# A change to a kernel

A Trainium2 kernel in raw Bass. Each change is traced through the code before it is run; then its result is given, and at the end why.

## The inputs

The reference program's inputs, by name, type and shape:

~~~text
L0_attn_src: float32 [4, 1024, 128]
L0_attn_ln1_g: float32 [128]
L0_attn_ln1_b: float32 [128]
L0_attn_ln2_g: float32 [128]
L0_attn_ln2_b: float32 [128]
L0_attn_W1: float32 [128, 512]
L0_attn_b1: float32 [512]
L0_attn_W2: float32 [512, 128]
L0_attn_b2: float32 [128]
L0_ffn_gate_w: float32 [8, 128]
L0_ffn_w1: float32 [8, 512, 128]
L0_ffn_b1: float32 [8, 512]
L0_ffn_w2: float32 [8, 128, 512]
L0_ffn_b2: float32 [8, 128]
L0_ffn_sw1: float32 [512, 128]
L0_ffn_sb1: float32 [512]
L0_ffn_sw2: float32 [128, 512]
L0_ffn_sb2: float32 [128]
L0_c: float32 [4, 128]
L0_wmod: float32 [128, 768]
~~~

## The kernel

This version passes the check below. Parts that the changes do not touch are left out, as marked.

~~~python
from contextlib import ExitStack
import concourse.bass as bass
from concourse import mybir
F32 = mybir.dt.float32
F16 = mybir.dt.float16
U8 = mybir.dt.uint8
BF16 = mybir.dt.bfloat16
I32 = mybir.dt.int32
ALU = mybir.AluOpType
ACT = mybir.ActivationFunctionType
AX = mybir.AxisListType
P = 128
D = 128
F = 512
B = 4
S = 1024
NT = 32
NU = 8
NX = 9
EPS = 1e-5
BIG = -1e9
TOKS = 256
CAP = NT * P + TOKS
ROW = D + 2
NTL = 2 * NT * P // TOKS + 7
SHARED = NX - 1
NSC = 16
NSTG = 2
NR, NY, NG, NM = 6, 4, 3, 14
NW = (NTL + 7) // 8
FIRST, ALIAS, COUNTS, EXPERTS = -22, 67, 83, 86
LATE = {3: dict(h2_T=57, gate=58, route_a=59, route_x=59, route_b=60, route_p=61, route_c=62, dispatch=62),
# ... lines 33 to 35 left out
        6: dict(ln3_a=70, ln3_n=71, ln3_b=72, ln4_a=72, ln4_n=73, ln4_b=74, payload=74, h2_T=75, gate=76, route_a=76,
                route_x=77, route_b=77, route_p=78, route_c=79, dispatch=79),
        7: dict(ln2_a=67, ln2_n=68, ln2_b=69, x1_T=69, x1_lo=70, ff_1=70, ff_1b=71, ff_r=71, ff_rb=72, ff_2=72,
                ln3_a=73, ln3_n=74, ln3_b=75, ln4_a=75, ln4_n=76, ln4_b=77, payload=77, h2_T=78, gate=79, route_a=79,
                route_x=80, route_b=80, route_p=81, route_c=82, dispatch=82)}
SHARED_AT = [67, 68, 71, 73, 74, 75, 76, 77, 78, 79, 80, 81, 82, 83, 84, 85]
def steps(at, period=8, count=NU, late=None, later=0):
    out = {}
    for u in range(count):
        k = LATE[u][late] + later if late in LATE.get(u, ()) else at + period * u
        out.setdefault(k, []).append(u)
    return out
VALUES, MAX_A, MAX_B, MAX_C = (steps(k, 4, 16) for k in (-5, -2, -2, -1))
KEYS = {-15: [0], -14: [1], -13: [2], **{4 * n - 8: [n] for n in range(3, 16)}}
PAIRS = steps(-1, 2, NT)
AHEAD = 6
MASKS = {-14: 0, -11: 1, -1: 2}
LN1_A, LN1_N, LN1_B, LN1_C, LN1_D = (
    {k + (8 * u if u > 1 else u): [u] for u in range(NU)} for k in (-22, -19, -18, -16, -15))
RESIDUAL = steps(9)
LN2_A, LN2_N, LN2_B = steps(12, late="ln2_a"), steps(13, late="ln2_n"), steps(14, late="ln2_b")
X1_T, X1_LO = steps(15, late="x1_T"), steps(16, late="x1_lo")
FF_1, FF_1B = steps(17, late="ff_1"), steps(19, late="ff_1b")
FF_R, FF_RB = steps(18, late="ff_r"), steps(20, late="ff_rb")
FF_2 = steps(21, late="ff_2")
LN3_A, LN3_N, LN3_B = steps(23, late="ln3_a"), steps(25, late="ln3_n"), steps(26, late="ln3_b")
LN4_A, LN4_N, LN4_B = steps(27, late="ln4_a"), steps(29, late="ln4_n"), steps(30, late="ln4_b")
PAYLOAD, H2_T = steps(32, late="payload"), steps(34, late="h2_T")
GATE, ROUTE_A, ROUTE_X = steps(35, late="gate"), steps(36, late="route_a"), steps(37, late="route_x")
ROUTE_B, ROUTE_P, ROUTE_C = steps(38, late="route_b"), steps(39, late="route_p"), steps(40, late="route_c")
DISPATCH = [steps(41 + t, late="dispatch", later=t) for t in range(4)]
ATT_A, ATT_B = steps(3, 2, NT), steps(4, 2, NT)
LOAD, SPLIT = steps(-8, 2, 2 + 2 * NX), steps(-6, 2, 2 + 2 * NX)
MODULATE, GATES = {-12: [0], -1: [1, 2]}, steps(3, 16, B)
NSH = 2 * NU
NQ = NSH + NTL
TILE = {SHARED_AT[q] if q < NSH else EXPERTS + q - NSH: q for q in range(NQ + 3)}
LAST = max(TILE)
def adaln_block_kernel(nc, src, c_t, wmod, ln1_g, ln1_b, ln2_g, ln2_b, aw1, ab1, aw2, ab2,
                       gate_t, w1_t, b1_t, w2_t, b2_r, out):
    ctx = ExitStack()
    with ctx:
        def sb(name, shape, dt=F32, stack=ctx):
            return stack.enter_context(nc.sbuf_tensor(name, shape, dt))
        def sem(name):
            return ctx.enter_context(nc.semaphore(name))
        V, A, T, G, Y = nc.vector, nc.scalar, nc.tensor, nc.gpsimd, nc.sync
        X = sb("X", [P, NT, D])
        H = sb("H", [P, NT, D])
        MOD = sb("MOD", [P, B, 7, D])
        SA, CA1, GA, SB, CB1, GB, BA = range(7)
        rows = sb("rows", [P, 4, D])
        w1h = sb("w1h", [P, NX, F], F16)
        w1l = sb("w1l", [P, NX, F], F16)
        w2c = sb("w2c", [P, NX, 4, 2, D], F16)
        a1h = sb("a1h", [P, F], F16)
        a1l = sb("a1l", [P, F], F16)
# ... lines 93 to 99 left out
        b2s = sb("b2s", [P, NX + 1, D], F16)
        ones2 = sb("ones2", [P, P], F16)
        nidx = sb("nidx", [2, 1])
        stg = sb("stg", [P, NSTG, F])
        ident = sb("ident", [P, P])
        id16 = sb("id16", [P, P], F16)
        own = sb("own", [64, 64], F16)
        far = sb("far", [64, P], F16)
        edge = sb("edge", [P, 2, P], BF16)
# ... lines 109 to 113 left out
        PAY = sb("PAY", [P, 2, 4, 2, ROW], I32)
        RT = sb("RT", [P, 2, 4, 5, 8])
        OO = sb("OO", [P, 2, 2, 4, 8])
        MB = sb("MB", [P, 2, 4, 8], BF16)
        gs = sb("gs", [P, 2, 4, 4])
        gs8 = sb("gs8", [P, 2, 8])
        SLF = sb("SLF", [P, 2, 2, 4])
        SL = sb("SL", [P, 2, 2, 4], I32)
        CAR = sb("CAR", [P, 8])
        CARB = sb("CARB", [P, 8], BF16)
        TOK = sb("TOK", [P, NT, 2], I32)
        codes = sb("codes", [P, 8])
        eoff = sb("eoff", [P, 8])
        lower = sb("lower", [P, P], BF16)
        onesb = sb("onesb", [P, P], BF16)
        onesr = sb("onesr", [32, P], F16)
# ... lines 130 to 134 left out
        ps = [ctx.enter_context(nc.psum_tensor(f"ps{i}", [P, 512], F32)) for i in range(8)]
        SM, ST, VO = ps[0:2], ps[2:4], ps[4]
        MISC = [*ps[5:8], VO, *SM, *ST]
# ... lines 138 to 148 left out
        PT = sb("PT", [P, 2, 2, F], F32, att)
        OS = sb("OS", [P, 2, 2, 2, 64], F32, att)
# ... lines 151 to 155 left out
        VW = sb("VW", [P, 2, 2, 2, D], F32, att)
        VP = sb("VP", [P, 2, 2, 8, 48], F32, att)
        hTh = sb("hTh", [P, 2, F], F16, att)
        hTl = sb("hTl", [P, 2, F], F16, att)
        QB = sb("QB", [P, 3, 8, 4, 2, 64], F16, att)
        KS = sb("KS", [P, 3, 2, 8, 256], F16, att)
# ... lines 162 to 166 left out
        tri = sb("tri", [1, 8, 8])
# ... lines 168 to 174 left out
        EID = sb("EID", [1, NW], I32)
# ... lines 176 to 178 left out
        RWI = sb("RWI", [1, 8 * NW], I32)
        padi = sb("padi", [1, 8], I32)
        padf = sb("padf", [1, 8])
        base = sb("base", [1, 8])
        PADR = sb("PADR", [P, 2, ROW], I32)
        XM = sb("XM", [P, NTL, 2, 2], I32)
# ... lines 185 to 188 left out
        ysb = sb("ysb", [P, NY, 2, D])
        YB = sb("YB", [P, NT, D])
        keys_d = nc.dram_tensor("scr_keys", (3, 8, 2, 8, B * S), F16, kind="Internal").ap()
        queries_d = nc.dram_tensor("scr_queries", (16, 3, 8, 2, 8, 256), F16, kind="Internal").ap()
        values_d = nc.dram_tensor("scr_values", (B * S, D), F32, kind="Internal").ap()
        rows_d = nc.dram_tensor("scr_rows", (8 * CAP + TOKS, ROW), I32, kind="Internal").ap()
        back_d = nc.dram_tensor("scr_back", (2 * NT * P, D), F32, kind="Internal").ap()
        d_x = [sem(f"d_x{u}") for u in range(NU)]
        d_ct, d_wm, d_rows, d_small = sem("d_ct"), sem("d_wm"), sem("d_rows"), sem("d_small")
        d_stg = [sem(f"d_stg{i}") for i in range(NSTG)]
        d_hT = sem("d_hT")
        d_hq = [sem(f"d_hq{i}") for i in range(2)]
        d_kept, d_ones = sem("d_kept"), sem("d_ones")
        d_keys = [sem(f"d_keys{i}") for i in range(3)]
        d_values = [sem(f"d_values{i}") for i in range(2)]
        d_max = sem("d_max")
        d_sent = [sem(f"d_sent{i}") for i in range(2)]
        d_pads, d_out = sem("d_pads"), sem("d_out")
        d_xt = [sem(f"d_xt{i}") for i in range(NR)]
        d_xm = [sem(f"d_xm{i}") for i in range(NM)]
        d_y = [sem(f"d_y{i}") for i in range(NY)]
        d_back = [sem(f"d_back{u}") for u in range(NU)]
        c_made = sem("c_made")
        MADE = {name: n + 1 for n, name in enumerate(
            "half onesr id own far onesb edge nidx vp id16 ones lower tok codes gt iota tri padr".split())}
        m_full = [sem(f"m_full{i}") for i in range(8)]
        m_free = [sem(f"m_free{i}") for i in range(8)]
        s_sm, s_st, s_vo = sem("s_sm"), sem("s_st"), sem("s_vo")
        a_sig, a_b2, a_hi, a_split, a_exp, a_vp, a_os, a_pay, a_ex = (
            sem(f"a_{n}") for n in "sig b2 hi split exp vp os pay ex".split())
        a_norm = [sem(f"a_norm{i}") for i in range(4)]
        s_dve = sem("s_dve")
        v_sig, v_silu, v_edge, v_b2, v_zero, v_own, v_mod, v_gate, v_max, v_nm, v_rest, v_res = (
            sem(f"v_{n}") for n in "sig silu edge b2 zero own mod gate max nm rest res".split())
        v_lm, v_mb, v_slots, v_car, v_pad, v_eid, v_rwi, v_xT, v_g, v_y, v_out, v_x2 = (
            sem(f"v_{n}") for n in "lm mb slots car pad eid rwi xT g y out x2".split())
        v_seed = [sem(f"v_seed{i}") for i in range(4)]
        v_scaled = [sem(f"v_scaled{i}") for i in range(4)]
        v_shifted = [sem(f"v_shifted{i}") for i in range(4)]
        s_pool = sem("s_pool")
        p_split, p_xb, p_att, p_rest, p_tok, p_zero = (
            sem(f"p_{n}") for n in "split xb att rest tok zero".split())
        p_rstd = [sem(f"p_rstd{i}") for i in range(4)]
        p_shifted = [sem(f"p_shifted{i}") for i in range(4)]
        def sent_back(u, c):
            first = NT * P * c + F * u
            return back_d[first:first + F, :].rearrange("(p t) d -> p t d", t=4)
        def bc(v):
            return v.unsqueeze(1).broadcast_to([P, 4, D])
        def unit(t, u):
            return t[:, 4 * u:4 * u + 4, :]
        pieces = [(aw1, a1h[:], a1l[:]), (aw2.rearrange("(j p) d -> p j d", p=P), a2h[:], a2l[:])]
        for e in range(NX):
            pieces.append((w1_t[:, e * F:(e + 1) * F], w1h[:, e, :], w1l[:, e, :]))
            pieces.append((w2_t[:, e * F:(e + 1) * F].rearrange("p (j d) -> p j d", d=D),
                           w2c[:, e, :, 0, :], w2c[:, e, :, 1, :]))
        def staged(n):
            s = stg[:, n % NSTG, :]
            return s.rearrange("p (j d) -> p j d", d=D) if len(pieces[n][1].shape) == 3 else s
        bank_of = {}
        def bank(*use):
            return MISC[bank_of[use][0]]
        def full(*use):
            i, before = bank_of[use]
            return m_full[i], before + 1
        def freed(*use):
            i, before = bank_of[use]
            return m_free[i], before + 1
        def frees(*use):
            return m_free[bank_of[use][0]]
        def first_half(n):
            return n % 4 == 0
        def last_half(n):
            return n % 4 == 3
        def stored(n):
            return n // 2 + (2 if n % 2 and not last_half(n) else 1)
        def values_landed(n):
            return 16 * sum(3 if first_half(i) or last_half(i) else 2 for i in range(n % 2, n + 1, 2))
        def shifted(u):
            return (v_shifted[0], u + 1) if u < 2 else (p_shifted[0], u - 1)
        def norm_on_scalar(u):
            return u < NU - 2
        wflat1 = [w[:].rearrange("p e f -> p (e f)").bitcast(U8) for w in (w1h, w1l)]
        w2f = w2c[:].rearrange("p e j h d -> p (e j h d)").bitcast(U8)
        b2f = b2s[:].rearrange("p e d -> p (e d)").bitcast(U8)
        b1f = b1c[:].rearrange("p e j -> p (e j)")
        def turned(u):
            return unit(H, u).rearrange("p t d -> p (t d)").bitcast(F16).rearrange("p (h n) -> p h n", h=2)
        LAG = dict(first=0, rest=1, second=2, send=3)
        def tile_of(step, part):
            q = TILE.get(step, -1) - LAG[part]
            return q if 0 <= q < NQ else None
        def tensor_program():
            ring = [0, 1, 2]
            used = [0] * 8
            def hold(i, use):
                bank_of[use] = i, used[i]
                if used[i]:
                    T.wait_ge(m_free[i], used[i])
                used[i] += 1
                return MISC[i]
            def take(*use):
                ring.append(ring.pop(0))
                return hold(ring[-1], use)
            def fill(ins, *use):
                ins.then_inc(m_full[bank_of[use][0]], 1)
            def window(k):
                n, c = k // 4, k % 4
                return lambda rows, g: KS[0:rows, n % 3, c % 2, g, P * (c // 2):P * (c // 2) + P]
            def queries(k):
                n, c = k // 4, k % 4
                return lambda rows, g: QB[0:rows, n % 3, g, c].rearrange("p h q -> p (h q)")
            def beyond(k):
                return {0: 0, 15: 1}.get(k % 16)
# ... lines 303 to 333 left out
            def smax(k):
                n, c = k // 4, k % 4
                keys, query, v = window(k), queries(k), beyond(k)
                if k == 0:
                    T.wait_ge(c_made, MADE["edge"])
                if c == 0:
                    if n < 3:
# ... lines 341 to 353 left out
            def transposed(name, u, view):
                bk = take(name, u)
                for j in range(4):
                    t = T.transpose(bk[:, 128 * j:128 * j + 128], view[:, j, :], ident[:])
                fill(t, name, u)
            def layer1(name, u, j, w1, xhi, xlo):
                bk = take(name, u, j)
                cs = slice(128 * j, 128 * j + 128)
                T.matmul(bk[:], w1[0][:, cs], xhi, start=True, stop=False)
                T.matmul(bk[:], w1[0][:, cs], xlo, start=False, stop=False)
                fill(T.matmul(bk[:], w1[1][:, cs], xhi, start=False, stop=True), name, u, j)
            def layer2(name, u, rh, rl, w2, brow):
                bk = take(name, u)
                for t in range(4):
                    o = bk[:, 128 * t:128 * t + 128]
                    for j in range(4):
                        lh = rh[:, j, 128 * t:128 * t + 128]
                        ll = rl[:, j, 128 * t:128 * t + 128]
                        T.matmul(o, lh, w2[0][:, j, :], start=(j == 0), stop=False)
                        T.matmul(o, lh, w2[1][:, j, :], start=False, stop=False)
                        T.matmul(o, ll, w2[0][:, j, :], start=False, stop=False)
                    t = T.matmul(o, ones2[:], b2s[:, brow, :], start=False, stop=True)
                fill(t, name, u)
            def modulate(b):
                for hlf in range(2):
                    bk = take("mod", b, hlf)
                    if b == 0 and hlf == 0:
                        T.wait_ge(v_silu, 1)
                        T.wait_ge(d_wm, 16)
                    fill(T.matmul(bk[:, 0:384], sBc[:, b, :], wm[:, 384 * hlf:384 * hlf + 384], start=True, stop=True),
                         "mod", b, hlf)
            words = {}
            columns = {}
            def first_layer(q, xhi, xlo, weights):
                for half in range(2):
                    bk = hold(4 + 2 * (q % 2) + half, ("first", q, half))
                    for jj in range(2):
                        o = bk[:, TOKS * jj:TOKS * jj + TOKS]
                        wh, wl = weights(2 * half + jj)
                        T.matmul(o, wh, xhi, start=True, stop=False)
                        T.matmul(o, wh, xlo, start=False, stop=False)
                        t = T.matmul(o, wl, xhi, start=False, stop=True)
                    fill(t, "first", q, half)
            def second_layer(q, weights, bias):
                bk = take("second", q)
                T.wait_ge(v_g, 2 * q + 2)
# ... lines 400 to 409 left out
            def shared_first(q):
                u, cs = q // 2, slice(TOKS * (q % 2), TOKS * (q % 2) + TOKS)
                if q == 0:
                    T.wait_ge(p_split, len(pieces))
                T.wait_ge(*freed("h2T", u))
                first_layer(q, turned(u)[:, 0, cs], turned(u)[:, 1, cs],
                            lambda j: (w1h[:, SHARED, P * j:P * j + P], w1l[:, SHARED, P * j:P * j + P]))
            def shared_second(q):
                second_layer(q, lambda j: (w2c[:, SHARED, j, 0], w2c[:, SHARED, j, 1]), b2s[:, SHARED, :])
            def expert_first(q):
                i = q - NSH
                if i == 0:
                    T.wait_ge(v_eid, 1)
                if i % 8 == 0:
                    words[i // 8] = T.value_load(EID[0:1, i // 8:i // 8 + 1], min_val=0, max_val=2 ** 24 - 1)
                e = columns[i] = T.snap(((words[i // 8] >> 3 * (i % 8)) & 7) * 2 * F)
                T.wait_ge(d_xt[i % NR], 16 * (i // NR + 1))
                first_layer(q, xT[:, i % NR, 0, :], xT[:, i % NR, 1, :],
                            lambda j: [w[:, 256 * j:][:, bass.ds(e, 256)].bitcast(F16) for w in wflat1])
            def expert_second(q):
                e = T.snap(columns.pop(q - NSH) * 2)
                second_layer(q, lambda j: [w2f[:, 4 * D * j + 2 * D * hl:][:, bass.ds(e, 2 * D)].bitcast(F16)
                                           for hl in range(2)], b2f[:, bass.ds(e >> 3, 2 * D)].bitcast(F16))
            for k in range(FIRST, LAST + 1):
# ... lines 434 to 439 left out
                for n in MAX_B.get(k, ()):
                    bk = take("nm", n)
                    if n == 0:
                        T.wait_ge(c_made, MADE["id16"])
                    T.wait_ge(v_nm, n + 1)
                    fill(T.transpose(bk[0:32, 0:64].bitcast(F16), nm[:].rearrange("p g c -> p (g c)"), id16[:]), "nm", n)
                if 0 <= k + AHEAD < 64:
                    smax(k + AHEAD)
                for u in GATE.get(k, ()):
                    bk = take("gate", u)
                    if u == 0:
                        T.wait_ge(c_made, MADE["gt"])
                    T.wait_ge(*freed("h2T", u))
                    for t in range(4):
                        o = bk[:, 8 * t:8 * t + 8]
# ... lines 455 to 463 left out
                for u in LN1_C.get(k, ()):
                    if u == 0:
                        T.wait_ge(c_made, MADE["id"])
                    T.wait_ge(*shifted(u))
                    transposed("hT", u, unit(H, u))
# ... lines 469 to 474 left out
                for u in FF_1.get(k, ()):
                    if u == 0:
                        T.wait_ge(p_split, 2)
                    T.wait_ge(*freed("x1T", u))
                    for j in range(2):
                        layer1("ff1", u, j, (a1h, a1l), xh[:], xl[:])
# ... lines 481 to 483 left out
                for u in FF_2.get(k, ()):
                    if u == 0:
                        T.wait_ge(v_b2, 1)
                        T.wait_ge(c_made, MADE["ones"])
                    if u < 6:
                        T.wait_ge(v_rest, 2 * u + 2)
# ... lines 490 to 500 left out
                for u in ROUTE_P.get(k, ()):
                    s = u % 2
                    bk = take("rank", u)
                    if u == 0:
                        T.wait_ge(c_made, MADE["lower"])
                        T.wait_ge(c_made, MADE["onesb"])
                    T.wait_ge(v_mb, u + 1)
                    T.wait_ge(v_car, u + 1)
# ... lines 509 to 529 left out
                q = tile_of(k, "first")
                if q is not None:
                    shared_first(q) if q < NSH else expert_first(q)
        def scalar_program():
            def high(name, u, hi):
                A.wait_ge(*full(name, u))
                A.activation(hi, bank(name, u)[:], ACT.Copy).then_inc(a_hi, 1)
                hi_count[name, u] = len(hi_count) + 1
            def normalise(ln, slot, u, o, view):
                A.wait_ge(p_rstd[ln], u + 1)
                for i in range(4):
                    z = A.activation(o[:, i, :], view[:, i, :], ACT.Identity, scale=vn[:, slot, i, 1:2],
                                     bias=nmean[:, slot, i:i + 1])
                z.then_inc(a_norm[ln], 1)
            def hidden1(name, u, j, rh, r, func, bias):
                A.wait_ge(*full(name, u, j))
                A.activation(r[:, j % 2, :], bank(name, u, j)[:], func, bias=bias[:, j:j + 1])
                A.activation(rh[:, j, :], bank(name, u, j)[:], func, bias=bias[:, j:j + 1]).then_inc(frees(name, u, j), 1)
            def ff_act(u, j):
                if u and j == 0:
                    A.wait_ge(*full("ff2", u - 1))
                if 4 * u + j >= 2:
                    w = 4 * u + j - 2
                    wu, wj = w // 4, w % 4
                    if wu < 6 and wj % 2:
                        A.wait_ge(p_rest, 2 * wu + wj // 2 + 1)
                    else:
                        A.wait_ge(v_rest, 2 * wu + wj // 2 + 1 if wu < 6 else 12 + 4 * (wu - 6) + wj + 1)
                hidden1("ff1", u, j, rh0, r32, ACT.Relu, ab1c)
            words = {}
            def gelus(q):
# ... lines 561 to 567 left out
                for half in range(2):
                    if q >= NG:
                        A.wait_ge(v_g, 2 * (q - NG) + half + 1)
                    A.wait_ge(*full("first", q, half))
                    for jj in range(2):
                        j = 2 * half + jj
                        bias = b1f[:, j:][:, bass.ds(e, 1)] if i >= 0 else b1c[:, SHARED, j:j + 1]
                        z = A.activation(g32[:, q % NG, TOKS * j:TOKS * j + TOKS],
                                         bank("first", q, half)[:, TOKS * jj:TOKS * jj + TOKS], ACT.Gelu, bias=bias)
                    z.then_inc(frees("first", q, half), 1)
            A.dma_start(ct[:], c_t).then_inc(d_ct, 16)
            for k in range(FIRST, LAST + 1):
# ... lines 580 to 585 left out
                if 1 <= k <= 64:
# ... lines 587 to 590 left out
                    A.activation(OS[:, (n // 2) % 2, :, n % 2, :],
                                 VO[:, 0:P].rearrange("p (r q) -> p r q", r=2), ACT.Copy).then_inc(a_os, 1)
                for n in SPLIT.get(k, ()):
                    A.wait_ge(d_stg[n % NSTG], 16 * (n // NSTG + 1))
                    A.activation(pieces[n][1], staged(n), ACT.Copy).then_inc(a_split, 1)
# ... lines 596 to 600 left out
                    A.activation(b2hi[:], b2row[:], ACT.Copy).then_inc(a_b2, 1)
                for m in PAIRS.get(k, ()):
                    n = m // 2
                    if m == 0:
                        A.wait_ge(c_made, MADE["vp"])
                    A.wait_ge(d_values[n % 2], values_landed(n))
                    if m >= 2:
                        A.wait_ge(s_vo, 2 * m - 2)
                    for w in range(2):
                        z = A.activation(VP[:, m % 2, w].rearrange("p i (a x) -> p i a x", a=3)[:, :, 0:3:2, 0:8],
                                         VW[:, n % 2, w, m % 2].rearrange("p (a i x) -> p i a x", a=2, x=8), ACT.Copy)
                    z.then_inc(a_vp, 1)
                for u in LN1_C.get(k, ()):
                    if u >= 2:
                        A.wait_ge(d_hT, 48 * (u - 1))
                        for i in range(2):
                            A.wait_ge(d_hq[i], 48 * (u - 1))
                    high("hT", u, hTh[:, u % 2, :])
                for u in X1_T.get(k, ()):
                    if u:
                        A.wait_ge(*full("ff1", u - 1, 3))
                    high("x1T", u, xh[:])
                for u in FF_1.get(k, ()):
                    for j in range(2):
                        ff_act(u, j)
                for u in FF_1B.get(k, ()):
                    for j in range(2, 4):
                        ff_act(u, j)
                for u in H2_T.get(k, ()):
# ... lines 630 to 656 left out
                q = tile_of(k, "first")
# ... lines 658 to 663 left out
        def vector_program():
            count = 0
            def did(ins):
                nonlocal count
                count += 1
                ins.then_inc(s_dve, 1)
                return count
            def stats(ln, slot, view):
                for i in range(4):
                    z = V.bn_stats(st6[:, slot, i, :], view[:, i, :])
                V.wait_ge(s_dve, did(z))
                for i in range(4):
                    z = V.bn_aggr(mv[:, slot, i, :], st6[:, slot, i, :])
                V.wait_ge(s_dve, did(z))
                V.tensor_scalar(vn[:, slot, :, 0], mv[:, slot, :, 1], EPS, None, ALU.add).then_inc(v_seed[ln], 1)
            def normalise(ln, slot, u, o, view):
                V.wait_ge(p_rstd[ln], u + 1)
                for i in range(4):
                    z = V.tensor_scalar(o[:, i, :], view[:, i, :], vn[:, slot, i, 1:2], nmean[:, slot, i:i + 1],
                                        ALU.mult, ALU.add)
                normed[ln, u] = did(z)
            def scaled(ln, u, view, scale):
                if (ln, u) in normed:
                    V.wait_ge(s_dve, normed[ln, u])
                else:
                    V.wait_ge(a_norm[ln], u + 1)
                return V.tensor_tensor(view, view, scale, ALU.mult)
            def low(name, u, hi, lo):
                V.wait_ge(a_hi, hi_count[name, u])
                V.tensor_tensor(lo, bank(name, u)[:], hi, ALU.subtract).then_inc(frees(name, u), 1)
            def rest(u, j):
                V.wait_ge(*freed("ff1", u, j))
                V.tensor_tensor(rl0[:, j, :], r32[:, j % 2, :], rh0[:, j, :], ALU.subtract).then_inc(v_rest, 1)
            def tile_rest(q):
                if q >= NG:
                    V.wait_ge(*full("second", q - NG))
                for half in range(2):
                    cs = slice(2 * TOKS * half, 2 * TOKS * half + 2 * TOKS)
                    V.wait_ge(*freed("first", q, half))
                    V.wait_ge(s_dve, did(V.tensor_copy(gh[:, q % NG, cs], g32[:, q % NG, cs])))
                    V.tensor_tensor(gl[:, q % NG, cs], g32[:, q % NG, cs], gh[:, q % NG, cs],
                                    ALU.subtract).then_inc(v_g, 1)
            def tile_send(q):
# ... lines 707 to 709 left out
                if i < 0:
# ... lines 711 to 715 left out
                    x = X[:, 4 * u + 2 * (q % 2):4 * u + 2 * (q % 2) + 2, :]
                    V.wait_ge(*freed("second", q))
                    V.tensor_tensor(x, x, tg[:, q % 2], ALU.add).then_inc(v_res, 1)
                else:
# ... lines 720 to 734 left out
            for k in range(FIRST, LAST + 1):
# ... lines 736 to 759 left out
                for u in LN3_A.get(k, ()):
                    Hu = unit(H, u)
                    V.wait_ge(*full("ff2", u))
                    V.tensor_tensor(Hu, bank("ff2", u)[:].rearrange("p (t d) -> p t d", d=D), Hu, ALU.add).then_inc(
                        frees("ff2", u), 1)
                    V.wait_ge(*freed("ff2", u))
                    stats(2, u, Hu)
                for u in ROUTE_A.get(k, ()):
# ... lines 768 to 770 left out
                    V.tensor_copy(lg, bank("gate", u)[:, 0:32].rearrange("p (t e) -> p t e", e=8)).then_inc(
                        frees("gate", u), 1)
                    V.wait_ge(*freed("gate", u))
                    V.wait_ge(s_dve, did(V.tensor_reduce(gs[:, s, 0, :], lg, AX.X, ALU.max)))
                    V.tensor_tensor(ex, lg, gs[:, s, 0, :].unsqueeze(2).broadcast_to(wide), ALU.subtract).then_inc(v_lm, 1)
                for u in ROUTE_C.get(k, ()):
# ... lines 777 to 779 left out
                    V.tensor_tensor(pos, bank("rank", u)[:, 0:32].rearrange("p (t e) -> p t e", e=8),
                                    eoff[:].unsqueeze(1).broadcast_to(wide), ALU.add).then_inc(frees("rank", u), 1)
                    V.wait_ge(*freed("rank", u))
                    V.wait_ge(s_dve, did(V.tensor_tensor(OO[:, s], OO[:, s], pos.unsqueeze(1).broadcast_to([P, 2, 4, 8]),
                                                         ALU.mult)))
# ... lines 785 to 800 left out
                if k == COUNTS:
                    V.wait_ge(*full("counts"))
                    V.wait_ge(c_made, MADE["iota"])
                    V.wait_ge(c_made, MADE["tri"])
                    V.tensor_copy(cnt[:], bank("counts")[:, 0:8]).then_inc(frees("counts"), 1)
                    V.wait_ge(*freed("counts"))
                    V.wait_ge(s_dve, did(V.tensor_tensor(padf[:], cnt[0:1], base[0:1], ALU.add)))
                    V.tensor_copy(padi[:], padf[:]).then_inc(v_pad, 1)
# ... lines 809 to 811 left out
                    V.wait_ge(s_dve, did(V.tensor_reduce(nti[:], t32[:], AX.X, ALU.add)))
                    V.wait_ge(s_dve, did(V.tensor_tensor(t64[:], tri[:], nti[0:1].unsqueeze(1).broadcast_to([1, 8, 8]),
                                                         ALU.mult)))
                    V.wait_ge(s_dve, did(V.tensor_reduce(inc[:], t64[:], AX.X, ALU.add)))
# ... lines 816 to 867 left out
                for u in ROUTE_B.get(k, ()):
# ... lines 869 to 873 left out
                    if u == 0:
                        V.wait_ge(c_made, MADE["codes"])
                    if u >= 2:
                        V.wait_ge(d_sent[u % 2], 128 * (u // 2))
# ... lines 878 to 892 left out
                    V.wait_ge(v_mb, u + 1)
                for b in ([0] if k == -20 else [n + 1 for n in MODULATE.get(k, ())]):
                    for hlf in range(2):
                        V.wait_ge(*full("mod", b, hlf))
                        V.tensor_copy(MOD[:, b, 3 * hlf:3 * hlf + 3, :],
                                      bank("mod", b, hlf)[:, 0:384].rearrange("p (a d) -> p a d", d=D)).then_inc(
                            frees("mod", b, hlf), 1)
                    V.wait_ge(*freed("mod", b, 0))
                    V.wait_ge(*freed("mod", b, 1))
                    V.tensor_scalar(MOD[:, b, CA1, :], MOD[:, b, CA1, :], 1.0, None, ALU.add)
                    mod_done[b] = did(V.tensor_scalar(MOD[:, b, CB1, :], MOD[:, b, CB1, :], 1.0, None, ALU.add))
                for b in GATES.get(k, ()):
                    if b == 0:
                        V.wait_ge(d_rows, 32)
                    g = MOD[:, b, GA:GB + 1:3, :]
                    V.tensor_scalar(tg[:, 0], g, 0.0, 2.0, ALU.is_ge, ALU.mult)
                    V.wait_ge(s_dve, did(V.scalar_tensor_tensor(tg[:, 1], g, -1.0, g, ALU.mult, ALU.max)))
                    V.wait_ge(s_dve, did(V.tensor_scalar(tg[:, 1], tg[:, 1], 0.25, None, ALU.max)))
                    V.wait_ge(s_dve, did(V.scalar_tensor_tensor(g, tg[:, 0], -1.0, tg[:, 1], ALU.add, ALU.mult)))
                    V.tensor_tensor(MOD[:, b, BA, :], MOD[:, b, GA, :], rows[:, 3, :], ALU.mult)
                    V.tensor_tensor(MOD[:, b, GA, :], MOD[:, b, GA, :], rows[:, 2, :], ALU.mult).then_inc(v_gate, 1)
                    V.wait_ge(v_gate, b + 1)
                if k == -13:
                    V.wait_ge(a_b2, 1)
                    V.wait_ge(c_made, MADE["nidx"])
                    V.wait_ge(s_dve, did(V.memset(b2s[:], 0.0)))
                    V.scalar_tensor_tensor(b2s[0:2], b2hi[:], nidx[:], b2row[:], ALU.mult, ALU.add).then_inc(v_b2, 1)
                    V.wait_ge(v_b2, 1)
                    V.memset(VW[0:32, 0, 0, 0], 0.0)
                    V.memset(VW[96:P, 1, 1, 1], 0.0).then_inc(v_edge, 1)
                if k in MASKS:
                    i = MASKS[k]
                    if i == 0:
                        V.wait_ge(c_made, MADE["own"])
                        V.wait_ge(c_made, MADE["far"])
                    if i == 2:
                        V.wait_ge(p_zero, 1)
                    V.tensor_copy(QB[0:64, i].rearrange("p g c h q -> p (g c h) q"),
                                  own[:].unsqueeze(1).broadcast_to([64, 64, 64]))
                    V.tensor_copy(KS[0:64, i].rearrange("p a g (w x) -> p (a g w) x", x=P),
                                  far[:].unsqueeze(1).broadcast_to([64, 32, P])).then_inc(v_own, 1)
                if k == 4:
                    V.memset(CAR[:], 0.0)
# ... lines 936 to 966 left out
        def gpsimd_program():
            count = 0
            def did(ins):
                nonlocal count
                count += 1
                ins.then_inc(s_pool, 1)
                return count
            def select(tile, cond, fill, base_, pattern, cm):
                return G.affine_select(out=tile, in_=tile, compare_op=cond, fill=fill, base=base_, pattern=pattern,
                                       channel_multiplier=cm)
            def zeros_then(t, value=0.0):
                G.wait_ge(s_pool, did(G.memset(t, value)))
            def diag(t, base_=0):
                return select(t, ALU.not_equal, 1.0, base_, [[-1, t.shape[-1]]], 1)
            def rstd(ln, slot, u):
                y = vn[:, slot, :, 1]
                G.wait_ge(v_seed[ln], u + 1)
                minus = did(G.tensor_scalar(nmean[:, slot], mv[:, slot, :, 0], -1.0, None, ALU.mult))
                G.wait_ge(c_made, MADE["half"])
                z = did(G.tensor_tensor(y, vn[:, slot, :, 0], mhalf[:], ALU.pow))
                G.wait_ge(s_pool, max(minus, z))
                G.tensor_tensor(nmean[:, slot], nmean[:, slot], y, ALU.mult).then_inc(p_rstd[ln], 1)
            def rest(u, j):
                G.wait_ge(*freed("ff1", u, j))
                G.tensor_tensor(rl0[:, j, :], r32[:, j % 2, :], rh0[:, j, :], ALU.subtract).then_inc(p_rest, 1)
            G.memset(mhalf[:], -0.5).then_inc(c_made, 1)
            G.memset(onesr[:], 1.0).then_inc(c_made, 1)
            zeros_then(ident[:])
            diag(ident[:]).then_inc(c_made, 1)
            zeros_then(own[:])
            select(own[:], ALU.not_equal, 32768.0, 0, [[-1, 64]], 1).then_inc(c_made, 1)
            zeros_then(far[:])
            G.wait_ge(s_pool, did(select(far[:], ALU.is_ge, -32768.0, 0, [[1, P]], -1)))
            select(far[:], ALU.is_ge, -32768.0, 64, [[-1, P]], 1).then_inc(c_made, 1)
            G.memset(onesb[:], 1.0).then_inc(c_made, 1)
            zeros_then(edge[:])
            G.memset(edge[0:1, 0, 0:32], BIG)
            G.memset(edge[0:1, 1, 96:P], BIG).then_inc(c_made, 1)
            G.iota(nidx[:], pattern=[[0, 1]], base=0, channel_multiplier=-1,
                   allow_small_or_imprecise_dtypes=True).then_inc(c_made, 1)
            G.memset(QB[:, 2].bitcast(I32), 0).then_inc(p_zero, 1)
            for k in range(FIRST, LAST + 1):
                if k == ALIAS:
                    G.wait_ge(p_att, NT)
                for u in FF_R.get(k, ()):
                    if u < 6:
                        rest(u, 1)
                for u in FF_RB.get(k, ()):
                    if u < 6:
                        rest(u, 3)
                for u in LN3_A.get(k, ()):
                    rstd(2, u, u)
                for t in ATT_B.get(k, ()):
                    if t % 4 == 0:
                        G.wait_ge(d_kept, 16 * (t // 4 + 1))
                    G.wait_ge(*freed("att", t))
                    G.tensor_tensor(H[:, t, :], H[:, t, :], atile[:, t % 2, :], ALU.add).then_inc(p_att, 1)
                for u in LN1_A.get(k, ()):
# ... lines 1025 to 1061 left out
                if k == -11:
                    zeros_then(id16[:])
                    diag(id16[:]).then_inc(c_made, 1)
                if k == 4:
                    zeros_then(ones2[:])
                    G.memset(ones2[0:2], 1.0).then_inc(c_made, 1)
                    zeros_then(lower[:], 1.0)
                    select(lower[:], ALU.is_gt, 0.0, 0, [[1, P]], -1).then_inc(c_made, 1)
                    G.iota(TOK[:].rearrange("p (u t) c -> p u t c", t=4), pattern=[[F, NU], [1, 4], [NT * P, 2]], base=0,
                           channel_multiplier=4).then_inc(c_made, 1)
# ... lines 1072 to 1078 left out
                if k == 69:
                    G.iota(i32f[:], pattern=[[TOKS, 16]], base=0, channel_multiplier=0, allow_small_or_imprecise_dtypes=True)
                    G.iota(til[:], pattern=[[1, 8 * NW]], base=0, channel_multiplier=0, allow_small_or_imprecise_dtypes=True)
                    G.iota(base[:], pattern=[[CAP, 8]], base=0, channel_multiplier=0,
                           allow_small_or_imprecise_dtypes=True).then_inc(c_made, 1)
                    for n in range(8):
                        G.memset(oct8[:, n:n + 1], float(8 ** n))
                    zeros_then(tri[:], 1.0)
                    select(tri[:], ALU.is_ge, 0.0, 0, [[1, 8], [-1, 8]], 0).then_inc(c_made, 1)
                    zeros_then(PADR[:], 0)
                    G.iota(PADR[:, :, D + 1:D + 2], pattern=[[0, 2], [0, 1]], base=2 * NT * P, channel_multiplier=1).then_inc(c_made, 1)
                for u in PAYLOAD.get(k, ()):
                    if u == 0:
                        G.wait_ge(c_made, MADE["tok"])
                    if u >= 2:
                        G.wait_ge(d_sent[u % 2], 128 * (u // 2))
# ... lines 1095 to 1097 left out
                    G.tensor_tensor(half[:, :, :, D:2 * D], unit(H, u).unsqueeze(2).broadcast_to([P, 4, 2, D]),
                                    half[:, :, :, 0:D], ALU.subtract).then_inc(p_tok, 1)
            for i in range(NTL):
                G.wait_ge(*freed("second", NSH + i))
                for c in range(2):
                    G.indirect_dma_start(back_d, bass.IndirectOffsetOnAxis(ap=XM[:, i, c, 1:2], axis=0),
                                         ysb[:, i % NY, c, :], None, bounds_check=2 * NT * P - 1,
                                         oob_is_err=False).then_inc(d_y[i % NY], 16)
        def sync_program():
            def fetch(i):
                if i >= NR:
                    Y.wait_ge(*full("first", NSH + i - NR, 1))
                r = Y.value_load(RWI[0:1, i:i + 1], min_val=0, max_val=8 * CAP)
                Y.dma_start_transpose(xT[:, i % NR], rows_d[bass.ds(r, TOKS), 0:D].bitcast(F16)).then_inc(d_xt[i % NR], 16)
                Y.dma_start(XM[:, i], rows_d[bass.ds(r, TOKS), D:D + 2].rearrange("(c p) w -> p c w", p=P)).then_inc(
                    d_xm[i % NM], 16)
# ... lines 1114 to 1120 left out
            Y.dma_start(gt32[:], gate_t).then_inc(d_small, 16)
            Y.dma_start(b2row[:, 0:NX, :], b2_r.rearrange("(a e) d -> a e d", a=1).broadcast_to([2, NX, D])).then_inc(d_small, 16)
            Y.dma_start(b2row[:, NX, :], ab2.rearrange("(a n) -> a n", a=1).broadcast_to([2, D])).then_inc(d_small, 16)
            Y.dma_start(ab1c[:], ab1).then_inc(d_small, 16)
            Y.dma_start(b1c[:], b1_t.rearrange("p (e j) -> p e j", j=4)).then_inc(d_small, 16)
            for i, v in enumerate((ln1_g, ln1_b)):
                Y.dma_start(rows[:, i, :], v.rearrange("(a n) -> a n", a=1).broadcast_to([P, D])).then_inc(d_small, 16)
            Y.wait_ge(c_made, MADE["onesr"])
            for i in range(3):
                Y.dma_start(KS[112:113, i].rearrange("p a g (w x) -> p (a g w) x", x=P), onesr[:]).then_inc(d_ones, 16)
            for k in range(FIRST, LAST + 1):
                if k == ALIAS:
                    Y.wait_ge(p_att, NT)
                for n in MAX_C.get(k, ()):
                    Y.wait_ge(*freed("nm", n))
                    Y.dma_start(QB[112:113, n % 3].rearrange("p g c h q -> p (g c) (h q)"), nmT[:]).then_inc(d_max, 16)
                for u in LN1_D.get(k, ()):
                    if u:
                        Y.wait_ge(d_hT, 48 * u)
                        for i in range(2):
                            Y.wait_ge(d_hq[i], 48 * u)
                        Y.wait_ge(d_kept, 16 * u)
                    for part, copies in ((hTh[:, u % 2, :], [(1, 0), (2, 1)]), (hTl[:, u % 2, :], [(0, 2)])):
                        if len(copies) == 2:
                            Y.wait_ge(a_hi, hi_count["hT", u])
                        else:
                            Y.wait_ge(*freed("hT", u))
                        for i, _ in copies:
                            Y.dma_start(keys_d[i, :, :, :, F * u:F * u + F].rearrange("d h g x -> (h g) d x"),
                                        part).then_inc(d_hT, 16)
                        for n in (2 * u, 2 * u + 1):
                            for _, i in copies:
                                Y.dma_start(queries_d[n, i].rearrange("d h g x -> (h g) d x"),
                                            part[:, 256 * (n % 2):256 * (n % 2) + 256]).then_inc(d_hq[n % 2], 16)
                    Y.wait_ge(*shifted(u))
                    Y.dma_start(values_d[F * u:F * u + F, :].rearrange("(t p) d -> p t d", p=P), unit(H, u)).then_inc(d_kept, 16)
                for n in KEYS.get(k, ()):
                    if n < 2:
                        Y.wait_ge(v_zero, n + 1)
                    elif n == 2:
                        Y.wait_ge(p_zero, 1)
                    else:
                        Y.wait_ge(s_st, 8 * (n - 2))
                    Y.wait_ge(d_hT, 48 * stored(n))
                    Y.wait_ge(d_hq[n % 2], 48 * (n // 2 + 1))
                    for h in range(2):
                        rows_ = slice(64 + 24 * h, 88 + 24 * h)
                        Y.dma_start(QB[rows_, n % 3, :, :, h].rearrange("p g c q -> p (g c) q"),
                                    queries_d[n, :, :, h].rearrange("s d g (c q) -> (s d) (g c) q", q=64)
                                    ).then_inc(d_keys[n % 3], 16)
                        keys = keys_d[:, :, h].rearrange("s d g x -> (s d) g x")
                        for par in range(2):
                            x = 256 * n - 32 + 64 * par
                            lo = 32 if first_half(n) and par == 0 else 0
                            hi = 224 if last_half(n) and par == 1 else 256
                            Y.dma_start(KS[rows_, n % 3, par, :, lo:hi], keys[:, :, x + lo:x + hi]).then_inc(d_keys[n % 3], 16)
                for n in VALUES.get(k, ()):
                    if n < 2:
                        Y.wait_ge(v_edge, 1)
                    else:
                        Y.wait_ge(a_vp, 2 * n - 2)
                    Y.wait_ge(d_kept, 16 * stored(n))
# ... lines 1183 to 1198 left out
                if k == 69:
                    Y.wait_ge(c_made, MADE["padr"])
                    Y.dma_start(rows_d[8 * CAP:8 * CAP + TOKS, :].rearrange("(p c) w -> p c w", c=2), PADR[:]).then_inc(
                        d_pads, 16)
# ... lines 1203 to 1221 left out
        hi_count = {}
# ... lines 1223 to 1228 left out
_ORDER = ["src", "c_t", "wmod", "ln1_g", "ln1_b", "ln2_g", "ln2_b", "aw1", "ab1", "aw2", "ab2",
          "gate_t", "w1_t", "b1_t", "w2_t", "b2_r"]
def kernel(**inputs):
# ... lines 1232 to 1252 left out
    for name in _ORDER:
        a = np.ascontiguousarray(laid[name])
        arrays[f"in_{name}"] = a
        args.append(nc.dram_tensor(f"in_{name}", a.shape, mybir.dt.from_np(a.dtype), kind="ExternalInput").ap())
    o = nc.dram_tensor("out_0", (4, 1024, 128), mybir.dt.float32, kind="ExternalOutput").ap()
# ... lines 1258 to 1261 left out
~~~

## The check

Each version is built for the chip and then run in the instruction-level simulator with its race detector on. The run must end, and the outputs must be finite and agree with the reference within bounds. A version can fail by a data race, a semaphore race, a deadlock, NaN or inf, wrong values, a read of memory that it has not written, or a refusal by the build. The simulator fills memory that was never written with NaN and refuses most reads of bytes that still belong to an earlier tile. The race detector takes semaphore waits and drains, with what follows from them, as order. Queue order serves between TensorE's matmuls and transposes, except in the row-tile case below; on another engine it does not order a compute instruction's write after an earlier compute instruction's read, whatever the distance. It also counts as data races, when nothing orders them, two engines on one PSUM bank and 32-partition quadrant, reads included; two matmuls from different row tiles of one tiling mode into one bank and quadrant; and two Pool instructions in which different Q7 cores both read or both write the same 16 partitions, the cores being counted from each operand's start partition. A wait on an engine's compute instruction covers its earlier compute instructions. Most reads of SBUF or PSUM bytes last written under another tensor's name are refused, padding included.

## Change 1, to the kernel above

~~~diff
--- before.py
+++ after.py
@@ -45,13 +45,15 @@
         k = LATE[u][late] + later if late in LATE.get(u, ()) else at + period * u
         out.setdefault(k, []).append(u)
     return out
-VALUES, MAX_A, MAX_B, MAX_C = (steps(k, 4, 16) for k in (-5, -2, -2, -1))
+VALUES, MAX_A, MAX_B = (steps(k, 4, 16) for k in (-5, -2, -2))
+MAX_C = {4 * n - 1 if n else -2: [n] for n in range(16)}
 KEYS = {-15: [0], -14: [1], -13: [2], **{4 * n - 8: [n] for n in range(3, 16)}}
 PAIRS = steps(-1, 2, NT)
 AHEAD = 6
-MASKS = {-14: 0, -11: 1, -1: 2}
+MASKS = {-15: 0, -11: 1, -1: 2}
 LN1_A, LN1_N, LN1_B, LN1_C, LN1_D = (
     {k + (8 * u if u > 1 else u): [u] for u in range(NU)} for k in (-22, -19, -18, -16, -15))
+STORE_LOW = {k + (u > 1): [u] for k, (u,) in LN1_D.items()}
 RESIDUAL = steps(9)
 LN2_A, LN2_N, LN2_B = steps(12, late="ln2_a"), steps(13, late="ln2_n"), steps(14, late="ln2_b")
 X1_T, X1_LO = steps(15, late="x1_T"), steps(16, late="x1_lo")
@@ -65,7 +67,8 @@
 ROUTE_B, ROUTE_P, ROUTE_C = steps(38, late="route_b"), steps(39, late="route_p"), steps(40, late="route_c")
 DISPATCH = [steps(41 + t, late="dispatch", later=t) for t in range(4)]
 ATT_A, ATT_B = steps(3, 2, NT), steps(4, 2, NT)
-LOAD, SPLIT = steps(-8, 2, 2 + 2 * NX), steps(-6, 2, 2 + 2 * NX)
+LOAD, SPLIT = ({**first, **{2 * n + k: [n] for n in range(2, 2 + 2 * NX)}} for first, k in (
+    ({FIRST: [0, 1]}, -8), ({-13: [0], -12: [1]}, -6)))
 MODULATE, GATES = {-12: [0], -1: [1, 2]}, steps(3, 16, B)
 NSH = 2 * NU
 NQ = NSH + NTL
@@ -210,7 +213,7 @@
         d_back = [sem(f"d_back{u}") for u in range(NU)]
         c_made = sem("c_made")
         MADE = {name: n + 1 for n, name in enumerate(
-            "half onesr id own far onesb edge nidx vp id16 ones lower tok codes gt iota tri padr".split())}
+            "half onesr id own far onesb edge bias vp id16 ones lower tok codes gt iota tri padr".split())}
         m_full = [sem(f"m_full{i}") for i in range(8)]
         m_free = [sem(f"m_free{i}") for i in range(8)]
         s_sm, s_st, s_vo = sem("s_sm"), sem("s_st"), sem("s_vo")
@@ -233,6 +236,12 @@
         def sent_back(u, c):
             first = NT * P * c + F * u
             return back_d[first:first + F, :].rearrange("(p t) d -> p t d", t=4)
+        def key_rows(u, i):
+            return keys_d[i, :, :, :, F * u:F * u + F].rearrange("d h g x -> (h g) d x")
+        def query_rows(n, i):
+            return queries_d[n, i].rearrange("d h g x -> (h g) d x")
+        def query_half(t, n):
+            return t[:, (n // 2) % 2, 256 * (n % 2):256 * (n % 2) + 256]
         def bc(v):
             return v.unsqueeze(1).broadcast_to([P, 4, D])
         def unit(t, u):
@@ -610,6 +619,12 @@
                         z = A.activation(VP[:, m % 2, w].rearrange("p i (a x) -> p i a x", a=3)[:, :, 0:3:2, 0:8],
                                          VW[:, n % 2, w, m % 2].rearrange("p (a i x) -> p i a x", a=2, x=8), ACT.Copy)
                     z.then_inc(a_vp, 1)
+                for u in LN1_D.get(k, ()):
+                    if u < 2:
+                        A.wait_ge(a_hi, hi_count["hT", u])
+                        for n in (2 * u, 2 * u + 1):
+                            for i in range(2):
+                                A.dma_start(query_rows(n, i), query_half(hTh, n)).then_inc(d_hq[n % 2], 16)
                 for u in LN1_C.get(k, ()):
                     if u >= 2:
                         A.wait_ge(d_hT, 48 * (u - 1))
@@ -914,8 +929,7 @@
                     V.wait_ge(v_gate, b + 1)
                 if k == -13:
                     V.wait_ge(a_b2, 1)
-                    V.wait_ge(c_made, MADE["nidx"])
-                    V.wait_ge(s_dve, did(V.memset(b2s[:], 0.0)))
+                    V.wait_ge(c_made, MADE["bias"])
                     V.scalar_tensor_tensor(b2s[0:2], b2hi[:], nidx[:], b2row[:], ALU.mult, ALU.add).then_inc(v_b2, 1)
                     V.wait_ge(v_b2, 1)
                     V.memset(VW[0:32, 0, 0, 0], 0.0)
@@ -1003,7 +1017,8 @@
             G.memset(edge[0:1, 0, 0:32], BIG)
             G.memset(edge[0:1, 1, 96:P], BIG).then_inc(c_made, 1)
             G.iota(nidx[:], pattern=[[0, 1]], base=0, channel_multiplier=-1,
-                   allow_small_or_imprecise_dtypes=True).then_inc(c_made, 1)
+                   allow_small_or_imprecise_dtypes=True)
+            G.memset(b2s[:].rearrange("p e d -> p (e d)").bitcast(I32), 0).then_inc(c_made, 1)
             G.memset(QB[:, 2].bitcast(I32), 0).then_inc(p_zero, 1)
             for k in range(FIRST, LAST + 1):
                 if k == ALIAS:
@@ -1140,18 +1155,18 @@
                         for i in range(2):
                             Y.wait_ge(d_hq[i], 48 * u)
                         Y.wait_ge(d_kept, 16 * u)
-                    for part, copies in ((hTh[:, u % 2, :], [(1, 0), (2, 1)]), (hTl[:, u % 2, :], [(0, 2)])):
-                        if len(copies) == 2:
-                            Y.wait_ge(a_hi, hi_count["hT", u])
-                        else:
-                            Y.wait_ge(*freed("hT", u))
-                        for i, _ in copies:
-                            Y.dma_start(keys_d[i, :, :, :, F * u:F * u + F].rearrange("d h g x -> (h g) d x"),
-                                        part).then_inc(d_hT, 16)
+                    Y.wait_ge(a_hi, hi_count["hT", u])
+                    for i in (1, 2):
+                        Y.dma_start(key_rows(u, i), hTh[:, u % 2, :]).then_inc(d_hT, 16)
+                    if u >= 2:
                         for n in (2 * u, 2 * u + 1):
-                            for _, i in copies:
-                                Y.dma_start(queries_d[n, i].rearrange("d h g x -> (h g) d x"),
-                                            part[:, 256 * (n % 2):256 * (n % 2) + 256]).then_inc(d_hq[n % 2], 16)
+                            for i in range(2):
+                                Y.dma_start(query_rows(n, i), query_half(hTh, n)).then_inc(d_hq[n % 2], 16)
+                for u in STORE_LOW.get(k, ()):
+                    Y.wait_ge(*freed("hT", u))
+                    Y.dma_start(key_rows(u, 0), hTl[:, u % 2, :]).then_inc(d_hT, 16)
+                    for n in (2 * u, 2 * u + 1):
+                        Y.dma_start(query_rows(n, 2), query_half(hTl, n)).then_inc(d_hq[n % 2], 16)
                     Y.wait_ge(*shifted(u))
                     Y.dma_start(values_d[F * u:F * u + F, :].rearrange("(t p) d -> p t d", p=P), unit(H, u)).then_inc(d_kept, 16)
                 for n in KEYS.get(k, ()):
~~~

### Trace

**Step 1. The hunks in order.**
- `MAX_C`: n=0 moves from step -1 to -2; n≥1 stays at 4n-1. It touches `nmT`, `QB[112]`, `d_max`.
- `MASKS`: mask 0 moves from -14 to -15. `STORE_LOW` is new: steps -15, -14, then `LN1_D`+1 for u≥2.
- `LOAD`/`SPLIT`: loads 0 and 1 go to FIRST (-22), splits 0 and 1 to -13 and -12; n≥2 keeps 2n-8 and 2n-6.
- `MADE`: "nidx" is renamed "bias" at the same position.
- Helpers `key_rows`, `query_rows`, `query_half`.
- Scalar: for u<2 it now issues the high query stores, incrementing `d_hq[n % 2]`.
- Vector: the `b2s` memset is removed. Pool: an I32 memset of `b2s` is added, carrying the `c_made` increment.
- Sync: high key stores stay, high query stores remain only for u≥2, and the low stores plus the `values_d` store move under `STORE_LOW`.

**Step 2. MAX_C at -2.** Does the wait of Sync have a producer?
`Y.wait_ge(*freed("nm", n))` for n=0 needs the nm transpose, which `MAX_B` places at -2 on the tensor queue, and a Vector copy in left-out lines. Sync at -2 blocks on that; the tensor transpose waits for `v_nm` ≥ 1, which Vector raises in left-out lines. `MAX_A` and `MAX_B` for n=0 were already at -2, so no printed wait turns back toward Sync's step -2 or later. No cycle appears in the printed lines.

**Step 3. MASKS at -15.** Mask 0 waits for `MADE["own"]` and `MADE["far"]`, both incremented by Pool before its loop begins. Pool's added memsets follow them. Closed by `select(far[:], ...).then_inc(c_made, 1)` standing in the prologue.

**Step 4. LOAD and SPLIT.** `stg` has NSTG=2 slots; loads 0 and 1 take slots 0 and 1, both fresh. Split 0 waits `d_stg[0]` ≥ 16, split 1 waits `d_stg[1]` ≥ 16. Load 2 is at -4, after splits at -13 and -12; its reuse wait is in left-out lines. Split 2 stands at -2 and waits `d_stg[0]` ≥ 32. The order 0, 1, 2, ... on each queue is unchanged, so the counts keep their meaning.

**Step 5. The `b2s` memset on Pool.** `b2s` is [128, 10, 128] F16: 1280 halves, 2560 bytes per partition, 640 I32 words. The bitcast divides evenly and zero is zero in either type. Pool writes SBUF only, which is legal. The increment moved from iota to the memset; a wait on it covers the earlier iota, by the check's rule.
Vector waits `MADE["bias"]` before `V.scalar_tensor_tensor(b2s[0:2], ...)`, which reads `nidx` and overwrites two rows. The removed `s_dve` wait only served the removed memset. The tensor queue reads `b2s` after `v_b2`, which follows the Pool memset transitively. Nothing is open here, and no other Pool increment of `c_made` changes its number.

**Step 6. Shapes of the helpers.** `query_half(hTh, n)` gives `hTh[:, (n // 2) % 2, ...]`. For n=2u or 2u+1 that is slot u % 2, as before. n=3: slot 1, columns 256:512. Keys: `key_rows(1, 0)` writes columns 512:1024, equal to the old expression. Copies: keys 1 and 2 from high, 0 from low; queries 0 and 1 from high, 2 from low. These agree with `[(1, 0), (2, 1)]` and `[(0, 2)]`.

**Step 7. Counting `d_hq`.** Per u and parity there are two high stores (32) and one low store (16), 48 in all. Total counts match all waits. The question is which increments can fill 48.
Before the change, Sync alone issued all of them, and the stores of u=1 came after
`Y.wait_ge(d_hq[i], 48 * u)` with u=1, so `d_hq[0]` could not pass 48 until all stores of u=0 were complete.
Now Scalar does this for u<2:
`A.wait_ge(a_hi, hi_count["hT", u])` followed by four `A.dma_start(...)`. It has no wait on `d_hq`.

**Step 8. Scalar by hand.** `LN1_C` is -16 for u=0 and -15 for u=1; `LN1_D` is -15 and -14. Inside one step the new loop comes ahead of `LN1_C`.
- k=-16: `high("hT", 0)`, `a_hi` becomes 1.
- k=-15: wait for `a_hi` ≥ 1, stores n=0 (two, +32 on `d_hq[0]`) and n=1 (+32 on `d_hq[1]`); then `high("hT", 1)`, which skips its waits since u<2.
- k=-14: wait for `a_hi` for u=1, stores n=2 (+32 on `d_hq[0]`) and n=3 (+32 on `d_hq[1]`).

`a_hi` speaks only of activations. `full("hT", 1)` follows the tensor transpose, which waits `shifted(1)`, that is `v_shifted[0]` ≥ 2, and a free bank. None of these printed waits needs a query store of u=0 to land.

**Step 9. Sync by hand.** At k=-15, `STORE_LOW` u=0 waits `freed("hT", 0)` and issues the low key store, then low query stores n=0 (+16 on `d_hq[0]`) and n=1. Then `KEYS` n=0 waits
`Y.wait_ge(d_hq[n % 2], 48 * (n // 2 + 1))`, value 48 on `d_hq[0]`.
The intended fill is 32 (Scalar, n=0) + 16 (Sync, n=0). But Scalar's n=2 stores may already be in flight: 32 + 32 = 64 without the low store of n=0, or 32 + 16 with one high store of n=0 outstanding. The wait can be met by different increments.
The Trainium skill's DMA page says that two DMAs in flight sharing one semaphore let a wait pass before the earlier one has landed, and that completion is not FIFO per issuing engine.

**Step 10. Could another wait hold Scalar back?** The release of the low part of u=0, `freed("hT", 0)`, comes from Vector and does not involve `d_hq`. Parts of the Scalar step (lines 580 to 585 and 596 to 600) are left out, so an unseen wait is not visible; but their text is untouched by the diff, and formerly Scalar had no reason at u=1 to wait for stores of u=0, because its slot is the other one. The first Scalar wait printed on `d_hq` is `LN1_C` u=2 at k=0, too late.

**Step 11. Further consumers.** `KEYS` n=0 reads `queries_d[0]` including row 2, which the low store writes, so the same gap also leaves that DRAM read unordered. `Y.wait_ge(d_hq[i], 48 * u)` at u=1 and `KEYS` n=1 on `d_hq[1]` ≥ 48 have the same ambiguity. For u≥2 Sync again issues everything after 48·u, and 96 at u=2 is all of u=0 and u=1, so that part holds.

**Step 12. STORE_LOW for u≥2.** u=2: high at step 1, low at step 2. `KEYS` n=4 at step 8 asks `d_hT` ≥ 48·`stored(4)` = 144, and Sync issued all of u=2 by then. `KEYS` n=3 at step 4 needs 96. `LN1_C` u=3 at step 8 asks 96, both earlier. No cycle.

**Step 13. Weighing.** The new Scalar stores of u=1 on `d_hq` are not ordered after u=0's 48: the wait for 48 at `KEYS` n=0 is not tied to u=0's increments. The unordered read of `queries_d[0]` is its consequence, so the semaphore is expected to be named first. The other hunks close. The forecast is a failure by a semaphore race on `d_hq`.

Verdict before the run: it fails with a semaphore race (chance of passing: 8 in 100).

### Result

The version failed with a semaphore race.

~~~text
SemaphoreRace: SP (I-13944) waits for semaphore $115 d_hq0 >= 48, which can be met by Activation (I-7944) (incremented it to 16), Activation (I-7945) (incremented it to 32), SP (I-13937) (incremented it to 48) and also by Activation (I-7945) (incremented it to 32), SP (I-13937) (incremented it to 48), Activation (I-7951) (incremented it to 64): on hardware the wait may pass after either.
~~~

## Trying a fix

Steps 7 to 9 found this fault. The message's SP wait for `d_hq0` >= 48 is `KEYS` n=0; Activation's I-7944 and I-7945 are the high stores of n=0, and I-7951 belongs to n=2, issued without a wait. Scalar must first see 48 on both `d_hq` semaphores.

~~~diff
--- before.py
+++ after.py
@@ -622,4 +622,7 @@
                 for u in LN1_D.get(k, ()):
                     if u < 2:
+                        if u:
+                            for i in range(2):
+                                A.wait_ge(d_hq[i], 48 * u)
                         A.wait_ge(a_hi, hi_count["hT", u])
                         for n in (2 * u, 2 * u + 1):
~~~

Scalar's stores of u=1 now follow all 48 counts of u=0, and Sync's low stores of u=1 already follow its own wait for 48, so no later increment can stand in for an earlier one. Scalar waits at -14 for Sync's stores at -15, which need only `a_hi` and Vector's release of hT 0, so a cycle is unlikely. The remaining risk is a second fault in left-out lines, around mask 0 or the staging loads. Chance of passing: 85 in 100.

The patched version passed the check.

The run confirms that Scalar's wait for 48 ends the race and causes no deadlock; it was not run on a chip. It is a cure. It gives up overlap: Scalar's u=1 stores, and all queued behind them, wait for u=0's. The message names no line, so `KEYS` n=0 was a reading. "need only `a_hi` and Vector's release" is false: Sync also passes `Y.wait_ge(c_made, MADE["onesr"])` first.

## Why change 1 failed

The rule is in the message and in the Trainium skill's DMA page: with two DMAs in flight on one semaphore, a wait can pass before the earlier one has landed. Before the change, Sync issued every query store and waited `Y.wait_ge(d_hq[i], 48 * u)` ahead of those of u=1. On a chip, `KEYS` could read `queries_d[0]` before the store landed; not run there.

The trace in hindsight. Steps 7 to 9 decided it and hold: step 9's "32 + 16 with one high store of n=0 outstanding" contains the message's second set if the 32 counts one n=0 and one n=2 store. The counts 48 and 96 recount correctly, and step 12's 144 is right, since `stored(4)` is 3.

Step 3's "Pool's added memsets" is false in its number: the diff adds one memset to Pool, that of `b2s`. Its conclusion about mask 0 does not rest on this.

Steps 2, 4 and 10 leaned on left-out lines. The other hunks stay unaltered in the patched version, which passed with all of them together; none was tested alone.

To carry over. When part of a stream of DMAs on a counted semaphore moves to another issuing queue, check, for each wait for a total, that every increment it does not count is ordered after that wait or after the increments it counts. A wait on the new queue for the earlier DMAs is one way to do so; without either order, a later DMA can help to reach the total.
